# A change to a kernel

A Trainium2 kernel in raw Bass. Each change is traced through the code before it is run; then its result is given, and at the end why.

## The inputs

From the reference program:

~~~python
kernel_name = 'mk_xattn_seq_d1_seqx_r4_c0a098'
~~~

The reference program's inputs, by name, type and shape:

~~~text
x: float32 [2, 1024, 256]
ctx_768: float32 [2, 154, 192]
L0_xattn_ln1_g: float32 [256]
L0_xattn_ln1_b: float32 [256]
L0_xattn_ln2_g: float32 [256]
L0_xattn_ln2_b: float32 [256]
L0_xattn_ln3_g: float32 [256]
L0_xattn_ln3_b: float32 [256]
L0_xattn_sa_wq: float32 [256, 1024]
L0_xattn_sa_wk: float32 [256, 1024]
L0_xattn_sa_wv: float32 [256, 1024]
L0_xattn_sa_wo: float32 [1024, 256]
L0_xattn_sa_bo: float32 [256]
L0_xattn_ca_wq: float32 [256, 1024]
L0_xattn_ca_wk: float32 [192, 1024]
L0_xattn_ca_wv: float32 [192, 1024]
L0_xattn_ca_wo: float32 [1024, 256]
L0_xattn_ca_bo: float32 [256]
L0_xattn_ff_w1: float32 [256, 2048]
L0_xattn_ff_b1: float32 [2048]
L0_xattn_ff_w2: float32 [1024, 256]
L0_xattn_ff_b2: float32 [256]
~~~

## The kernel

This version passes the check below. Parts that the changes do not touch are left out, as marked.

~~~python
from contextlib import ExitStack
import concourse.bass as bass
from concourse import mybir
F32 = mybir.dt.float32
F32R = mybir.dt.float32r
ALU = mybir.AluOpType
ACT = mybir.ActivationFunctionType
AX = mybir.AxisListType
BATCH, SEQ, DM = 2, 1024, 256
DC, TC = 192, 154
HEADS, DH = 16, 64
DA = HEADS * DH
DFF = 1024
ROWS = BATCH * SEQ
P = 128
KD = DM // P
KC, PC = 2, DC // 2
HALF = 512
NBLK = ROWS // HALF
PAIRS = HEADS // 2
NPAIR = BATCH * PAIRS
EPS = 1e-5
SCALE = DH ** -0.5
class Plan:
    def __init__(self, own):
        self.own = own
        self.keys = SEQ if own else TC
        self.ks = P if own else TC // 2
        self.kt = self.keys // self.ks
        self.units = 2 * self.kt
        self.kin = KD if own else KC
        self.pin = P if own else PC
        self.kcols = [(c, min(HALF, self.keys - c)) for c in range(0, self.keys, HALF)]
        self.khalf = len(self.kcols)
        self.prep = (["K"] * self.khalf + ["Q"] * 2 + ["V"] * self.khalf + ["T"] * self.khalf + ["M"] * 2)
        self.nprep = len(self.prep)
        self.nsplit = self.khalf + 2
        self.at = {"K": 0, "Q": self.khalf, "V": self.khalf + 2, "T": 2 * self.khalf + 2, "M": 3 * self.khalf + 2}
        self.tiles = 16 * self.khalf if own else 8
        self.steps = self.order_own() if own else self.order_context()
    def order_own(self):
        nxt = {0: [("K", 0)], 1: [("K", 1)], 2: [("Q", 0)], 3: [("Q", 1)], 6: [("V", 0)], 7: [("V", 1)],
               8: [("T", 0)], 9: [("T", 1)], 12: [("M", 0)]}
        n = 0
        for u in range(5, 15):
            upto = (16 * (u - 4) + 4) // 5
            nxt.setdefault(u, [])
            nxt[u] += [("X", t) for t in range(n, upto)]
            n = upto
            if u == 9:
                nxt[u].append(("C", 0))
            if u == 14:
                nxt[u].append(("C", 1))
        out = []
        for u in range(self.units):
            if u == 0:
                out += [("M", "cur", 1), ("O", "cur", 0)]
            out.append(("S", "cur", u))
            out.append(("P", "prev", self.units - 1) if u == 0 else ("P", "cur", u - 1))
            out += {2: [("D", "prev", 1)], 4: [("Y", "prev", (1, 0))], 5: [("Y", "prev", (1, 1))],
                    10: [("D", "cur", 0)], 12: [("Y", "cur", (0, 0))], 13: [("Y", "cur", (0, 1))]}.get(u, [])
            out += [(kind, "next", a) for kind, a in nxt.get(u, [])]
            if u == 8:
                out.append(("W", "after", 0))
        return out
    def order_context(self):
        X = lambda a, b: [("X", "next", t) for t in range(a, b)]
        return [("M", "cur", 1), ("O", "cur", 0), ("S", "cur", 0), ("P", "prev", 3), ("K", "next", 0), ("Q", "next", 0),
                ("S", "cur", 1), ("P", "cur", 0), ("D", "prev", 1), ("Q", "next", 1), ("V", "next", 0), ("Y", "prev", (1, 0)),
                ("W", "after", 0),
                ("S", "cur", 2), ("P", "cur", 1), ("Y", "prev", (1, 1)), ("T", "next", 0)] + X(0, 4) + [("C", "next", 0),
                ("S", "cur", 3), ("D", "cur", 0), ("P", "cur", 2)] + X(4, 8) + [("C", "next", 1),
                ("Y", "cur", (0, 0)), ("M", "next", 0), ("Y", "cur", (0, 1))]
    def order(self, j, have):
        of = {"prev": j - 1, "cur": j, "next": j + 1, "after": j + 2}
        par = {"prev": 1, "cur": 0, "next": 1, "after": 0}
        return [(kind, of[w], a, par[w]) for kind, w, a in self.steps if w in have]
    def added(self, u):
        return (u // self.kt) * (self.kt - 1) + max(u % self.kt, 1)
SELF, CROSS = Plan(True), Plan(False)
def after(eng, sem, value):
    if not isinstance(value, int) or value > 0:
        eng.wait_ge(sem, value)
def fixed(eng, value):
    return value if isinstance(value, int) else eng.snap(value)
def bodies(eng, plan, emit):
    emit(plan.order(-1, ("next",)), 1, first=True)
    emit(plan.order(0, ("cur", "next", "after")), 0)
    with eng.Fori(1, NPAIR - 2, 2) as j:
        emit(plan.order(j, ("prev", "cur", "next", "after")), 1)
        emit(plan.order(j + 1, ("prev", "cur", "next", "after")), 0)
    emit(plan.order(NPAIR - 1, ("prev", "cur")), 1)
    emit(plan.order(NPAIR, ("prev",)), 0)
def block_kernel(nc, io, out):
    with ExitStack() as ctx:
        sem_names = {}
        def sem(name):
            sem_names[name] = ctx.enter_context(nc.semaphore(name))
            return sem_names[name]
        def sb(name, shape, dt=F32, of=ctx):
            return of.enter_context(nc.sbuf_tensor(name, shape, dt))
        xT = sb("xT", [P, KD, ROWS])
        h_hi = sb("h_hi", [P, KD, ROWS], F32R)
        h_lo = sb("h_lo", [P, KD, ROWS], F32R)
        ident = sb("ident", [P, P])
        ones = sb("ones", [P, DH])
        mean_w = sb("mean_w", [P, P])
        eps = sb("eps", [P, 1])
        NORM_V, FF_V = 3 * KD, 2 * DFF // P
        vecs = sb("vecs", [P, 3 * NORM_V + FF_V])
        vec_rows = sb("vec_rows", [3 * NORM_V + FF_V, P])
        ln_g = lambda L, k: vecs[:, L * NORM_V + k:L * NORM_V + k + 1]
        ln_b = lambda L, k: vecs[:, L * NORM_V + KD + k:L * NORM_V + KD + k + 1]
        out_b = lambda L, k: vecs[:, L * NORM_V + 2 * KD + k:L * NORM_V + 2 * KD + k + 1]
        ff_b1 = lambda f: vecs[:, 3 * NORM_V + f:3 * NORM_V + f + 1]
        psum = ctx.enter_context(nc.psum_tensor("psum", [P, 8, HALF], F32))
        attn = ExitStack()
# ... lines 118 to 124 left out
        wo_lo = [sb(f"wo_lo{b}", [P, DM], F32R, attn) for b in range(2)]
        kk = [sb(f"kk{b}", [P, 2, SEQ], F32R, attn) for b in range(2)]
        kl = [sb(f"kl{b}", [P, 2, SEQ], F32R, attn) for b in range(2)]
        qq = [sb(f"qq{b}", [P, 2, SEQ], F32R, attn) for b in range(2)]
        qm = [sb(f"qm{b}", [P, 2, SEQ], F32R, attn) for b in range(2)]
        val = [sb(f"val{b}", [P, SELF.kt, P], F32, attn) for b in range(2)]
        m_part = sb("m_part", [P, 2, 2, 4, 2], F32, attn)
        m_cols = [sb(f"m_cols{b}", [P, P], F32, attn) for b in range(2)]
# ... lines 133 to 136 left out
        valT = sb("valT", [P, 2, HALF], F32, late)
        probs = [sb(f"probs{b}", [P, 2, HALF], F32, late) for b in range(4)]
        acc = [sb(f"acc{b}", [P, 2, HALF], F32, late) for b in range(2)]
        recip = sb("recip", [P, HALF], F32, late)
# ... lines 141 to 145 left out
        x_in = sb("x_in", [P, ROWS // P, DM], F32, norm)
        c_in = sb("c_in", [CROSS.ks, BATCH * CROSS.kt, DC], F32, norm)
        cen = [sb(f"cen{b}", [P, KD, HALF], F32, norm) for b in range(2)]
        sq = [sb(f"sq{b}", [P, KD, HALF], F32, norm) for b in range(2)]
# ... lines 150 to 156 left out
        KF = DFF // P
# ... lines 158 to 191 left out
        def names(pre):
            return {n: sem(f"{pre}_{n}") for n in (
                "w_loaded", "w_hi", "w_lo", "wo_loaded", "wo_hi", "wo_lo", "prep_ready", "prep_free", "split_hi",
                "moved", "x_ready", "x_read", "m_cols", "m_moved0", "m_moved1", "s_ready", "exp_done", "pv_done", "acc_done",
                "fold_ready", "fold_free", "norm_done", "o_hi", "o_lo")}
        sems = {SELF: names("self"), CROSS: names("cross")}
# ... lines 198 to 211 left out
        W = {SELF: (io["sa_wq"], io["sa_wk"], io["sa_wv"], io["sa_wo"]),
             CROSS: (io["ca_wq"], io["ca_wk"], io["ca_wv"], io["ca_wo"])}
        SRC = {SELF: (h_hi, h_lo), CROSS: (c_hi, c_lo)}
        SC, PV, MX, PREP, FOLD = 0, 2, 4, 6, 7
        def cols(start, n):
            return bass.ds(start, n)
        block = ctx.enter_context(nc.Block())
        @block.sync
        def _(sp):
            for n in range(NBLK):
                t = HALF // P
                sp.dma_start(x_in[:, n * t:(n + 1) * t, :],
                             io["x"].rearrange("b (t p) d -> p (b t) d", p=P)[:, n * t:(n + 1) * t, :]).then_inc(s_x[n], 16)
            sp.dma_start(c_in[:], io["ctx"].rearrange("b (t p) d -> p (b t) d", p=CROSS.ks)).then_inc(s_ctx, 16)
            for i, (g, b, nb) in enumerate((("ln1_g", "ln1_b", "sa_bo"), ("ln2_g", "ln2_b", "ca_bo"), ("ln3_g", "ln3_b", "ff_b2"))):
                for v, name in enumerate((g, b, nb)):
# ... lines 228 to 230 left out
            def attention(plan, h_count):
                S = sems[plan]
                wq, wk, wv, wo = W[plan]
                def load_w(J):
                    p0 = fixed(sp, (J % PAIRS) * P)
                    after(sp, S["w_lo"], J)
                    for i, w in enumerate((wq, wk, wv)):
                        n, kin = (P, KD) if i == 0 else (plan.pin, plan.kin)
                        sp.dma_start(w_raw[0:n, i, 0:kin, :],
                                     w.rearrange("(k p) c -> p k c", p=n)[:, :, cols(p0, P)]).then_inc(S["w_loaded"], 16)
                def emit(steps, par, first=False):
                    if first:
                        if plan is SELF:
                            load_w(0)
# ... lines 245 to 248 left out
                    for kind, J, a, dp in steps:
                        b = par ^ dp
                        g = plan.nprep * J + plan.at.get(kind, 0)
                        if kind == "W":
                            load_w(J)
# ... lines 254 to 257 left out
                        elif kind in ("K", "Q"):
                            split = fixed(sp, g + a + 1)
                            if kind == "K" and a == 0:
                                after(sp, S["s_ready"], 2 * plan.units * (J - 1))
                            sp.wait_ge(S["prep_free"], split)
                            s = a if kind == "K" else 2 + a
                            c0, n = plan.kcols[a] if kind == "K" else (a * HALF, HALF)
                            both, single, lo = (kk[b], kl[b], None) if kind == "K" else (qq[b], qm[b], 1)
                            own, other = slice(0, DH), slice(DH, P)
                            for h in range(2):
# ... lines 268 to 274 left out
                        elif kind == "M":
                            sp.wait_ge(S["prep_free"], g + a + 1)
                            for h in range(2):
                                row = DH if h == 0 else 0
                                sp.dma_start(qm[b][row:row + 1, h, a * HALF:(a + 1) * HALF].rearrange("o (t c) -> o t c", t=4).bitcast(F32),
                                             m_rows[a][4 * h:4 * h + 4, :].bitcast(F32)).then_inc(S[f"m_moved{a}"], 16)
                bodies(sp, plan, emit)
# ... lines 282 to 295 left out
        def _(pe):
            def bank(n, width=HALF):
                return psum[:, n, 0:width]
            pe.wait_ge(s_const, 1)
            for n in range(NBLK):
# ... lines 301 to 310 left out
            for k in range(KC):
                for t in range(BATCH * CROSS.kt):
                    mm = pe.transpose(psum[0:PC, 6 + k, t * CROSS.ks:(t + 1) * CROSS.ks],
                                      c_in[:, t, k * PC:(k + 1) * PC], ident[0:CROSS.ks, 0:CROSS.ks])
                mm.then_inc(s_ct_ready, 1)
            def normalise(L):
# ... lines 317 to 319 left out
                else:
                    S = sems[SELF if L == 1 else CROSS]
# ... lines 322 to 333 left out
            def attention(plan, h_count):
                S = sems[plan]
                src_hi, src_lo = SRC[plan]
                def project(which, src, kin, pin, c0, n):
                    hi, lo = src
                    for k in range(kin):
                        a_hi, a_lo = w_hi[0:pin, which, k, :], w_lo[0:pin, which, k, :]
                        x_hi, x_lo = hi[0:pin, k, cols(c0, n)], lo[0:pin, k, cols(c0, n)]
                        for m, (w, x) in enumerate(((a_hi, x_hi), (a_hi, x_lo), (a_lo, x_hi))):
                            mm = pe.matmul(bank(PREP, n), w, x, start=(k == 0 and m == 0), stop=(k == kin - 1 and m == 2))
                    return mm
                def emit(steps, par, first=False):
                    if first:
                        pe.wait_ge(s_h, h_count)
                        pe.wait_ge(s_const_v, 3)
                        if plan is CROSS:
                            pe.wait_ge(s_ct, KC)
                    for kind, J, a, dp in steps:
                        b = par ^ dp
                        g = plan.nprep * J + plan.at.get(kind, 0)
                        if kind in "KQV":
                            if kind == "K" and a == 0:
                                pe.wait_ge(S["w_lo"], J + 1)
                            after(pe, S["prep_free"], g + a)
                            if kind == "Q":
                                mm = project(0, (h_hi, h_lo), KD, P, (J // PAIRS) * SEQ + a * HALF, HALF)
                            else:
                                c0, n = plan.kcols[a]
                                mm = project(1 if kind == "K" else 2, (src_hi, src_lo), plan.kin, plan.pin,
                                             (J // PAIRS) * plan.keys + c0, n)
                            mm.then_inc(S["prep_ready"], 1)
                        elif kind == "T":
                            pe.wait_ge(S["prep_free"], g + a)
                            n = plan.kt // plan.khalf
                            for t in range(n):
                                mm = pe.transpose(psum[0:plan.ks, PREP, t * P:(t + 1) * P],
                                                  valT[:, a, t * plan.ks:(t + 1) * plan.ks], ident[:])
                            mm.then_inc(S["prep_ready"], 1)
                        elif kind == "X":
                            n = plan.tiles * J + a
                            if a == 0:
                                pe.wait_ge(S["moved"], 96 * plan.nsplit * (J + 1))
                            after(pe, S["x_read"], n - 1)
                            if plan.khalf == 2:
                                half, h, t, kh = a // 16, a // 2 % 2, a // 4 % 4, a % 2
                                q0 = half * HALF + t * P
                                mm = pe.matmul(bank(MX + a % 2), qq[b][:, h, q0:q0 + P], kk[b][:, h, kh * HALF:(kh + 1) * HALF],
                                               start=True, stop=True)
                            else:
                                for h in range(2):
                                    mm = pe.matmul(psum[:, MX + a % 2, h * plan.keys:(h + 1) * plan.keys],
                                                   qq[b][:, h, a * P:(a + 1) * P], kk[b][:, h, 0:plan.keys], start=True, stop=True)
                            mm.then_inc(S["x_ready"], 1)
                        elif kind == "M":
                            pe.wait_ge(S["m_cols"], 2 * J + a + 1)
                            pe.wait_ge(S["prep_free"], g + a)
                            pe.transpose(psum[:, PREP, 0:P], m_cols[a][:], ident[:]).then_inc(S["prep_ready"], 1)
                        elif kind == "S":
                            half, kt = a // plan.kt, a % plan.kt
                            if kt == 0:
                                pe.wait_ge(S[f"m_moved{half}"], 32 * (J + 1))
                            ks = slice(kt * plan.ks, (kt + 1) * plan.ks)
                            qs = slice(half * HALF, (half + 1) * HALF)
                            for h in range(2):
                                after(pe, S["exp_done"], 2 * plan.units * J + 2 * a + h - 1)
                                pe.matmul(psum[0:plan.ks, SC + h, :], kk[b][:, h, ks], qq[b][:, h, qs], start=True, stop=False)
                                pe.matmul(psum[0:plan.ks, SC + h, :], kl[b][:, h, ks], qm[b][:, h, qs],
                                          start=False, stop=True).then_inc(S["s_ready"], 1)
                        elif kind == "P":
                            half, kt = a // plan.kt, a % plan.kt
                            if kt == 0:
                                after(pe, S["norm_done"], 2 * J + half - 1)
                            pe.wait_ge(S["exp_done"], 2 * plan.units * J + 2 * a + 2)
                            for h in range(2):
                                d = slice(h * DH, (h + 1) * DH)
                                mm = pe.matmul(psum[d, PV + half, :], val[b][0:plan.ks, kt, d], probs[a % 4][0:plan.ks, h, :],
                                               start=(kt == 0), stop=(kt == plan.kt - 1))
                            mm.then_inc(S["pv_done"], 1)
                        elif kind == "D":
                            pe.wait_ge(S["acc_done"], (plan.kt - 1) * (2 * J + a + 1))
                            after(pe, S["fold_free"], 6 * J + 3 * a)
                            for h in range(2):
                                mm = pe.matmul(psum[h * DH:(h + 1) * DH, FOLD, :], ones[0:plan.ks, :], acc[a][0:plan.ks, h, :],
                                               start=True, stop=True)
                            mm.then_inc(S["fold_ready"], 1)
                        elif kind == "Y":
                            half, m = a
                            if m == 0:
                                pe.wait_ge(S["o_lo"], 2 * J + half + 1)
                                pe.wait_ge(S["wo_lo"], J + 1)
                            pe.wait_ge(S["fold_free"], 6 * J + 3 * half + 1 + m)
                            mc = slice(m * P, (m + 1) * P)
                            pe.matmul(bank(FOLD), wo_hi[b][:, mc], o_hi[:], start=True, stop=False)
                            pe.matmul(bank(FOLD), wo_hi[b][:, mc], o_lo[:], start=False, stop=False)
                            pe.matmul(bank(FOLD), wo_lo[b][:, mc], o_hi[:], start=False, stop=True).then_inc(S["fold_ready"], 1)
                bodies(pe, plan, emit)
            def feed_forward():
                def turn(n):
                    pe.wait_ge(s_yT, n + 1)
                    after(pe, s_rows, 2 * n)
                    for t in range(4):
                        for m in range(KD):
                            mm = pe.transpose(psum[:, 6 + t // 2, (t % 2) * DM + m * P:(t % 2) * DM + (m + 1) * P],
                                              yT[:, m, t * P:(t + 1) * P], ident[:])
                        if t % 2:
                            mm.then_inc(s_turn, 1)
                def down(n, f):
                    q = KF * n + f
                    if f == 0:
                        after(pe, s_yT, n)
                    pe.wait_ge(s_hid_lo, q + 1)
                    for m in range(KD):
                        mc = slice(m * P, (m + 1) * P)
                        for i, (w, x) in enumerate(((w2_hi, hid_hi), (w2_hi, hid_lo), (w2_lo, hid_hi))):
                            mm = pe.matmul(bank(4 + m), w[:, f, mc], x[:, f % 2, :], start=(f == 0 and i == 0),
                                           stop=(f == KF - 1 and i == 2))
                    mm.then_inc(s_y, 1)
                def one(n, tail):
                    for f in range(KF):
                        q = KF * n + f
                        for c, bk, ready, read in ((DFF + f * P, 2 + f % 2, s_gate, s_gel), (f * P, f % 2, s_lin, s_hid)):
                            after(pe, read, q - 1)
                            for k in range(KD):
                                for i, (w, x) in enumerate(((w1_hi, h_hi), (w1_hi, h_lo), (w1_lo, h_hi))):
                                    mm = pe.matmul(bank(bk), w[:, k, c:c + P], x[:, k, cols(n * HALF, HALF)],
                                                   start=(k == 0 and i == 0), stop=(k == KD - 1 and i == 2))
                            mm.then_inc(ready, 1)
                        if f:
                            down(n, f - 1)
                        if f == 2 and tail:
                            turn(n - 1)
                    down(n, KF - 1)
                pe.wait_ge(s_w1_lo, 3)
                pe.wait_ge(s_h, 3 * NBLK)
                one(0, False)
                with pe.Fori(1, NBLK) as n:
                    one(n, True)
                turn(NBLK - 1)
            normalise(0)
# ... lines 473 to 478 left out
        def _(dve):
# ... lines 480 to 482 left out
            for b in range(2):
                dve.memset(m_cols[b][:], 0.0)
                dve.memset(qm[b][:].bitcast(F32), 0.0)
                dve.memset(kl[b][:].bitcast(F32), 0.0).then_inc(s_klz, 1)
                dve.wait_ge(s_klz, b + 1)
                dve.memset(kl[b][DH:DH + 1, 0, :].bitcast(F32), -1.0)
                dve.memset(kl[b][0:1, 1, :].bitcast(F32), -1.0).then_inc(s_const_v, 1)
            for n in range(NBLK):
                for k in range(KD):
# ... lines 492 to 529 left out
            def attention(plan, h_count):
                S = sems[plan]
                def emit(steps, par, first=False):
                    if first:
                        dve.wait_ge(s_h, h_count)
                        dve.wait_ge(s_bias, 2 * h_count)
                    for kind, J, a, dp in steps:
                        g = plan.nprep * J + plan.at.get(kind, 0)
                        if kind in "KQ":
                            s = a if kind == "K" else 2 + a
# ... lines 540 to 543 left out
                        elif kind == "X":
                            dve.wait_ge(S["x_ready"], plan.tiles * J + a + 1)
                            if plan.khalf == 2:
                                half, h, t, kh = a // 16, a // 2 % 2, a // 4 % 4, a % 2
                                dve.tensor_reduce(m_part[:, half, h, t, kh:kh + 1], psum[:, MX + a % 2, :], AX.X,
                                                  ALU.max).then_inc(S["x_read"], 1)
                            else:
# ... lines 551 to 561 left out
                        elif kind == "D":
# ... lines 563 to 565 left out
                            dve.wait_ge(S["fold_free"], f)
                            dve.wait_ge(S["pv_done"], plan.units * J + plan.kt * (a + 1))
                            after(dve, S["o_lo"], 2 * J + a)
                            dve.tensor_tensor(oT[:], psum[:, PV + a, :], recip[:], ALU.mult).then_inc(S["norm_done"], 1)
                        elif kind == "Y":
                            half, m = a
                            dve.wait_ge(S["fold_ready"], 6 * J + 3 * half + 2 + m)
                            x = xT[:, m, cols((J // PAIRS) * SEQ + half * HALF, HALF)]
                            dve.tensor_tensor(x, x, psum[:, FOLD, :], ALU.add).then_inc(S["fold_free"], 1)
                bodies(dve, plan, emit)
            def feed_forward():
# ... lines 577 to 582 left out
                def lo(n, f):
                    q = KF * n + f
                    dve.wait_ge(s_hid_hi, q + 1)
                    dve.tensor_tensor(hid_lo[:, f % 2, :], hid[:, f % 2, :], hid_hi[:, f % 2, :], ALU.subtract).then_inc(s_hid_lo, 1)
                def one(n):
                    for f in range(KF):
                        q = KF * n + f
                        dve.wait_ge(s_gel, q + 1)
                        dve.wait_ge(s_lin, q + 1)
                        if f >= 2 or not isinstance(n, int):
                            after(dve, s_hid_lo, q - 1)
                        dve.scalar_tensor_tensor(hid[:, f % 2, :], psum[:, f % 2, :], ff_b1(f), gel[:, f % 2, :],
# ... lines 595 to 611 left out
        def _(act):
# ... lines 613 to 626 left out
                        act.wait_ge(s_aff, KD * (NBLK * L + 2 * i + u + 1))
                        act.activation(h_hi[:, :, cols((2 * i + u) * HALF, HALF)], sq[u][:], ACT.Copy).then_inc(s_hhi, 1)
            def attention(plan, h_count):
                S = sems[plan]
                def split_w(J):
                    act.wait_ge(S["w_loaded"], 48 * (J + 1))
                    after(act, S["prep_ready"], plan.nprep * (J - 1) + plan.at["T"])
                    if plan is SELF:
                        act.activation(w_hi[:], w_raw[:], ACT.Copy).then_inc(S["w_hi"], 1)
                    else:
                        act.activation(w_hi[:, 0, :, :], w_raw[:, 0, :, :], ACT.Copy).then_inc(S["w_hi"], 1)
                        act.activation(w_hi[0:PC, 1:3, :, :], w_raw[0:PC, 1:3, :, :], ACT.Copy).then_inc(S["w_hi"], 1)
                def emit(steps, par, first=False):
                    if first:
                        split_w(0)
                    for kind, J, a, dp in steps:
                        b = par ^ dp
                        g = plan.nprep * J + plan.at.get(kind, 0)
                        if kind == "W":
                            split_w(J)
                        elif kind == "O":
                            act.wait_ge(S["wo_loaded"], 16 * (J + 1))
                            after(act, S["fold_ready"], 6 * (J - 1))
                            act.activation(wo_hi[b][:], wo_raw[:], ACT.Copy).then_inc(S["wo_hi"], 1)
                        elif kind in "KQ":
                            s = a if kind == "K" else 2 + a
                            n = plan.kcols[a][1] if kind == "K" else HALF
                            act.wait_ge(S["prep_ready"], g + a + 1)
                            if a == 0:
                                after(act, S["moved"], 96 * plan.nsplit * J)
                            act.activation(split_hi[:, s, 0:n], psum[:, PREP, 0:n], ACT.Copy).then_inc(S["split_hi"], 1)
                        elif kind == "V":
                            act.wait_ge(S["prep_ready"], g + a + 1)
                            n = plan.kcols[a][1]
                            act.activation(valT[:, a, 0:n], psum[:, PREP, 0:n], ACT.Copy).then_inc(S["prep_free"], 1)
                        elif kind == "T":
                            act.wait_ge(S["prep_ready"], g + a + 1)
                            n = plan.kt // plan.khalf
                            act.activation(val[b][0:plan.ks, a * n:(a + 1) * n, :],
                                           psum[0:plan.ks, PREP, 0:n * P].rearrange("p (t d) -> p t d", t=n),
                                           ACT.Copy).then_inc(S["prep_free"], 1)
                        elif kind == "S":
                            for h in range(2):
                                if h == 0:
                                    after(act, S["pv_done"], plan.units * J + a - 3)
                                    back = a - 4
                                    if back < 0:
                                        back += plan.units
                                        after(act, S["acc_done"], 2 * (plan.kt - 1) * (J - 1) + plan.added(back))
                                    else:
                                        after(act, S["acc_done"], 2 * (plan.kt - 1) * J + plan.added(back))
                                act.wait_ge(S["s_ready"], 2 * plan.units * J + 2 * a + h + 1)
                                act.activation(probs[a % 4][0:plan.ks, h, :], psum[0:plan.ks, SC + h, :], ACT.Exp,
                                               scale=SCALE).then_inc(S["exp_done"], 1)
                        elif kind == "D":
                            act.wait_ge(S["norm_done"], 2 * J + a + 1)
                            after(act, S["fold_ready"], 6 * J + 3 * a)
                            act.activation(o_hi[:], oT[:], ACT.Copy).then_inc(S["o_hi"], 1)
                def emit_w1(steps, par, first=False):
                    emit(steps, par, first)
                    if first:
                        split_w(1)
                bodies(act, plan, emit_w1)
            def feed_forward():
                act.wait_ge(s_vecs, 1)
                act.wait_ge(s_w1[0], 16)
                act.activation(w1_hi[:, 0, :], w1_raw[:, 0, :], ACT.Copy).then_inc(s_w1_hi, 1)
                act.wait_ge(s_w1[1], 16)
                act.activation(w1_hi[:, 1, :], w1_raw[:, 1, :], ACT.Copy).then_inc(s_w1_hi, 1)
                act.wait_ge(s_w1[2], 16)
                act.activation(w2_hi[:], w2_raw[:], ACT.Copy).then_inc(s_w1_hi, 1)
                def hi(n, f):
                    q = KF * n + f
                    act.wait_ge(s_hid, q + 1)
                    after(act, s_y, q - 1)
                    act.activation(hid_hi[:, f % 2, :], hid[:, f % 2, :], ACT.Copy).then_inc(s_hid_hi, 1)
                def store(n):
                    for r in range(2):
                        act.wait_ge(s_turn, 2 * n + r + 1)
                        after(act, s_out, 32 * n)
                        act.activation(rows_out[:, 2 * r:2 * r + 2, :],
                                       psum[:, 6 + r, :].rearrange("p (t d) -> p t d", t=2), ACT.Copy).then_inc(s_rows, 1)
                def one(n, tail):
                    for f in range(KF):
                        q = KF * n + f
                        act.wait_ge(s_gate, q + 1)
                        after(act, s_hid, q - 1)
                        act.activation(gel[:, f % 2, :], psum[:, 2 + f % 2, :], ACT.Gelu,
                                       bias=ff_b1(KF + f)).then_inc(s_gel, 1)
                        if f:
                            hi(n, f - 1)
                        if f == 3 and tail:
                            store(n - 1)
                    hi(n, KF - 1)
                one(0, False)
                with act.Fori(1, NBLK) as n:
                    one(n, True)
                store(NBLK - 1)
            normalise(0)
            attention(SELF, NBLK)
            normalise(1)
            attention(CROSS, 2 * NBLK)
            normalise(2)
            feed_forward()
        @block.gpsimd
        def _(pool):
            pool.memset(ident[:], 0.0).then_inc(s_identz, 1)
            pool.wait_ge(s_identz, 1)
            pool.affine_select(out=ident[:], in_=ident[:], compare_op=ALU.not_equal, fill=1.0, base=0,
                               pattern=[[-1, P]], channel_multiplier=1).then_inc(s_const, 1)
            def attention(plan, h_count):
                S = sems[plan]
                def split_w(J):
                    if plan is SELF:
                        pool.wait_ge(S["w_hi"], J + 1)
                        pool.tensor_tensor(w_lo[:], w_raw[:], w_hi[:], ALU.subtract).then_inc(S["w_lo"], 1)
                    else:
                        pool.wait_ge(S["w_hi"], 2 * J + 2)
                        pool.tensor_tensor(w_lo[:, 0, :, :], w_raw[:, 0, :, :], w_hi[:, 0, :, :], ALU.subtract)
                        pool.tensor_tensor(w_lo[0:PC, 1:3, :, :], w_raw[0:PC, 1:3, :, :], w_hi[0:PC, 1:3, :, :],
                                           ALU.subtract).then_inc(S["w_lo"], 1)
                def emit(steps, par, first=False):
                    if first:
                        split_w(0)
                    for kind, J, a, dp in steps:
                        b = par ^ dp
                        if kind == "W":
                            split_w(J)
                        elif kind == "O":
                            pool.wait_ge(S["wo_hi"], J + 1)
                            pool.tensor_tensor(wo_lo[b][:], wo_raw[:], wo_hi[b][:], ALU.subtract).then_inc(S["wo_lo"], 1)
                        elif kind == "S":
                            half, kt = a // plan.kt, a % plan.kt
                            if kt == 0:
                                continue
                            now, last = probs[a % 4][0:plan.ks], probs[(a - 1) % 4][0:plan.ks]
                            total = acc[half][0:plan.ks]
                            if kt == 1:
                                after(pool, S["fold_ready"], 6 * (J - 1) + 3 * half + 1)
                            else:
                                pool.wait_ge(S["acc_done"], 2 * (plan.kt - 1) * J + plan.added(a) - 1)
                            pool.wait_ge(S["exp_done"], 2 * plan.units * J + 2 * a + 2)
                            pool.tensor_tensor(total, last if kt == 1 else total, now, ALU.add).then_inc(S["acc_done"], 1)
                        elif kind == "D":
                            pool.wait_ge(S["o_hi"], 2 * J + a + 1)
                            pool.tensor_tensor(o_lo[:], oT[:], o_hi[:], ALU.subtract).then_inc(S["o_lo"], 1)
                def emit_w1(steps, par, first=False):
                    emit(steps, par, first)
                    if first:
                        split_w(1)
                bodies(pool, plan, emit_w1)
            attention(SELF, NBLK)
            attention(CROSS, 2 * NBLK)
_NAMES = {"x": "x", "ctx_768": "ctx"}
_PREFIX = "L0_xattn_"
_INS = ["x", "ctx_768"] + [_PREFIX + n for n in (
    "ln1_g", "ln1_b", "ln2_g", "ln2_b", "ln3_g", "ln3_b", "sa_wq", "sa_wk", "sa_wv", "sa_wo", "sa_bo",
    "ca_wq", "ca_wk", "ca_wv", "ca_wo", "ca_bo", "ff_w1", "ff_b1", "ff_w2", "ff_b2")]
def kernel(**inputs):
    import numpy as _np
    import concourse.bacc as _bacc
    from concourse import mybir as _mybir
    from concourse.bass_utils import run_bass_kernel_spmd as _run
    nc = _bacc.Bacc("TRN2", target_bir_lowering=False, num_devices=1)
    arrays, io = {}, {}
    for name in _INS:
        a = _np.ascontiguousarray(inputs[name])
        arrays[f"in_{name}"] = a
        io[_NAMES.get(name, name.removeprefix(_PREFIX))] = nc.dram_tensor(
            f"in_{name}", a.shape, _mybir.dt.from_np(a.dtype), kind="ExternalInput").ap()
    out = nc.dram_tensor("out", (BATCH, SEQ, DM), _mybir.dt.float32, kind="ExternalOutput").ap()
    block_kernel(nc, io, out)
    r = _run(nc, [arrays], core_ids=[0])
    return r.results[0]["out"]
~~~

## The check

Each version is built for the chip and then run in the instruction-level simulator with its race detector on. The run must end, and the outputs must be finite and agree with the reference within bounds. A version can fail by a data race, a semaphore race, a deadlock, NaN or inf, wrong values, a read of memory that it has not written, or a refusal by the build. The simulator fills memory that was never written with NaN and refuses most reads of bytes that still belong to an earlier tile. The race detector takes semaphore waits and drains, with what follows from them, as order. Queue order serves between TensorE's matmuls and transposes, except in the row-tile case below; on another engine it does not order a compute instruction's write after an earlier compute instruction's read, whatever the distance. It also counts as data races, when nothing orders them, two engines on one PSUM bank and 32-partition quadrant, reads included; two matmuls from different row tiles of one tiling mode into one bank and quadrant; and two Pool instructions in which different Q7 cores both read or both write the same 16 partitions, the cores being counted from each operand's start partition. A wait on an engine's compute instruction covers its earlier compute instructions. Most reads of SBUF or PSUM bytes last written under another tensor's name are refused, padding included.

## Change 1, to the kernel above

~~~diff
--- before.py
+++ after.py
@@ -39,38 +39,28 @@
         self.tiles = 16 * self.khalf if own else 8
         self.steps = self.order_own() if own else self.order_context()
     def order_own(self):
-        nxt = {0: [("K", 0)], 1: [("K", 1)], 2: [("Q", 0)], 3: [("Q", 1)], 6: [("V", 0)], 7: [("V", 1)],
-               8: [("T", 0)], 9: [("T", 1)], 12: [("M", 0)]}
-        n = 0
-        for u in range(5, 15):
-            upto = (16 * (u - 4) + 4) // 5
-            nxt.setdefault(u, [])
-            nxt[u] += [("X", t) for t in range(n, upto)]
-            n = upto
-            if u == 9:
-                nxt[u].append(("C", 0))
-            if u == 14:
-                nxt[u].append(("C", 1))
+        first = {0: [("M", "cur", 1), ("O", "cur", 0)]}
+        extra = {0: [("K", "next", 0)], 1: [("Y", "prev", (0, 0)), ("K", "next", 1)],
+                 2: [("Y", "prev", (0, 1)), ("Q", "next", 0)], 3: [("Q", "next", 1)],
+                 4: [("D", "prev", 1), ("V", "next", 0)], 5: [("V", "next", 1)], 6: [("T", "next", 0)],
+                 7: [("Y", "prev", (1, 0)), ("T", "next", 1)], 8: [("Y", "prev", (1, 1)), ("W", "after", 0)],
+                 9: [("C", "next", 0)], 11: [("M", "next", 0)], 13: [("C", "next", 1)], 14: [("D", "cur", 0)]}
         out = []
         for u in range(self.units):
-            if u == 0:
-                out += [("M", "cur", 1), ("O", "cur", 0)]
-            out.append(("S", "cur", u))
-            out.append(("P", "prev", self.units - 1) if u == 0 else ("P", "cur", u - 1))
-            out += {2: [("D", "prev", 1)], 4: [("Y", "prev", (1, 0))], 5: [("Y", "prev", (1, 1))],
-                    10: [("D", "cur", 0)], 12: [("Y", "cur", (0, 0))], 13: [("Y", "cur", (0, 1))]}.get(u, [])
-            out += [(kind, "next", a) for kind, a in nxt.get(u, [])]
-            if u == 8:
-                out.append(("W", "after", 0))
+            x = [("X", "next", 4 * (u - 6) + i) for i in range(4)] if 6 <= u < 14 else []
+            out += first.get(u, []) + x[0:1] + [("S", "cur", (u, 0))] + x[1:2] + [("S", "cur", (u, 1))] + x[2:3]
+            out += [("P", "prev", self.units - 1) if u == 0 else ("P", "cur", u - 1)] + x[3:4] + extra.get(u, [])
         return out
     def order_context(self):
-        X = lambda a, b: [("X", "next", t) for t in range(a, b)]
-        return [("M", "cur", 1), ("O", "cur", 0), ("S", "cur", 0), ("P", "prev", 3), ("K", "next", 0), ("Q", "next", 0),
-                ("S", "cur", 1), ("P", "cur", 0), ("D", "prev", 1), ("Q", "next", 1), ("V", "next", 0), ("Y", "prev", (1, 0)),
-                ("W", "after", 0),
-                ("S", "cur", 2), ("P", "cur", 1), ("Y", "prev", (1, 1)), ("T", "next", 0)] + X(0, 4) + [("C", "next", 0),
-                ("S", "cur", 3), ("D", "cur", 0), ("P", "cur", 2)] + X(4, 8) + [("C", "next", 1),
-                ("Y", "cur", (0, 0)), ("M", "next", 0), ("Y", "cur", (0, 1))]
+        def x(t):
+            return [("X", "next", t)]
+        def s(u):
+            return [("S", "cur", (u, 0)), ("S", "cur", (u, 1))]
+        return ([("M", "cur", 1), ("O", "cur", 0)] + s(0) + [("K", "next", 0), ("P", "prev", 3), ("D", "prev", 1), ("Q", "next", 0)]
+                + s(1) + [("V", "next", 0), ("P", "cur", 0), ("Q", "next", 1), ("W", "after", 0)]
+                + s(2) + [("Y", "prev", (1, 0)), ("P", "cur", 1), ("T", "next", 0)] + x(0) + x(1) + [("Y", "prev", (1, 1))]
+                + x(2) + s(3) + [("D", "cur", 0)] + x(3) + [("C", "next", 0)] + x(4) + [("P", "cur", 2)] + x(5)
+                + [("M", "next", 0)] + x(6) + x(7) + [("C", "next", 1), ("Y", "cur", (0, 0)), ("Y", "cur", (0, 1))])
     def order(self, j, have):
         of = {"prev": j - 1, "cur": j, "next": j + 1, "after": j + 2}
         par = {"prev": 1, "cur": 0, "next": 1, "after": 0}
@@ -389,16 +379,16 @@
                             pe.wait_ge(S["prep_free"], g + a)
                             pe.transpose(psum[:, PREP, 0:P], m_cols[a][:], ident[:]).then_inc(S["prep_ready"], 1)
                         elif kind == "S":
-                            half, kt = a // plan.kt, a % plan.kt
-                            if kt == 0:
+                            u, h = a
+                            half, kt = u // plan.kt, u % plan.kt
+                            if kt == 0 and h == 0:
                                 pe.wait_ge(S[f"m_moved{half}"], 32 * (J + 1))
                             ks = slice(kt * plan.ks, (kt + 1) * plan.ks)
                             qs = slice(half * HALF, (half + 1) * HALF)
-                            for h in range(2):
-                                after(pe, S["exp_done"], 2 * plan.units * J + 2 * a + h - 1)
-                                pe.matmul(psum[0:plan.ks, SC + h, :], kk[b][:, h, ks], qq[b][:, h, qs], start=True, stop=False)
-                                pe.matmul(psum[0:plan.ks, SC + h, :], kl[b][:, h, ks], qm[b][:, h, qs],
-                                          start=False, stop=True).then_inc(S["s_ready"], 1)
+                            after(pe, S["exp_done"], 2 * plan.units * J + 2 * u + h - 1)
+                            pe.matmul(psum[0:plan.ks, SC + h, :], kk[b][:, h, ks], qq[b][:, h, qs], start=True, stop=False)
+                            pe.matmul(psum[0:plan.ks, SC + h, :], kl[b][:, h, ks], qm[b][:, h, qs],
+                                      start=False, stop=True).then_inc(S["s_ready"], 1)
                         elif kind == "P":
                             half, kt = a // plan.kt, a % plan.kt
                             if kt == 0:
@@ -666,18 +656,14 @@
                                            psum[0:plan.ks, PREP, 0:n * P].rearrange("p (t d) -> p t d", t=n),
                                            ACT.Copy).then_inc(S["prep_free"], 1)
                         elif kind == "S":
-                            for h in range(2):
-                                if h == 0:
-                                    after(act, S["pv_done"], plan.units * J + a - 3)
-                                    back = a - 4
-                                    if back < 0:
-                                        back += plan.units
-                                        after(act, S["acc_done"], 2 * (plan.kt - 1) * (J - 1) + plan.added(back))
-                                    else:
-                                        after(act, S["acc_done"], 2 * (plan.kt - 1) * J + plan.added(back))
-                                act.wait_ge(S["s_ready"], 2 * plan.units * J + 2 * a + h + 1)
-                                act.activation(probs[a % 4][0:plan.ks, h, :], psum[0:plan.ks, SC + h, :], ACT.Exp,
-                                               scale=SCALE).then_inc(S["exp_done"], 1)
+                            u, h = a
+                            if h == 0:
+                                after(act, S["pv_done"], plan.units * J + u - 3)
+                                pair, back = (J, u - 4) if u >= 4 else (J - 1, u - 4 + plan.units)
+                                after(act, S["acc_done"], 2 * (plan.kt - 1) * pair + plan.added(back))
+                            act.wait_ge(S["s_ready"], 2 * plan.units * J + 2 * u + h + 1)
+                            act.activation(probs[u % 4][0:plan.ks, h, :], psum[0:plan.ks, SC + h, :], ACT.Exp,
+                                           scale=SCALE).then_inc(S["exp_done"], 1)
                         elif kind == "D":
                             act.wait_ge(S["norm_done"], 2 * J + a + 1)
                             after(act, S["fold_ready"], 6 * J + 3 * a)
@@ -756,16 +742,17 @@
                             pool.wait_ge(S["wo_hi"], J + 1)
                             pool.tensor_tensor(wo_lo[b][:], wo_raw[:], wo_hi[b][:], ALU.subtract).then_inc(S["wo_lo"], 1)
                         elif kind == "S":
-                            half, kt = a // plan.kt, a % plan.kt
-                            if kt == 0:
+                            u, h = a
+                            half, kt = u // plan.kt, u % plan.kt
+                            if kt == 0 or h == 0:
                                 continue
-                            now, last = probs[a % 4][0:plan.ks], probs[(a - 1) % 4][0:plan.ks]
+                            now, last = probs[u % 4][0:plan.ks], probs[(u - 1) % 4][0:plan.ks]
                             total = acc[half][0:plan.ks]
                             if kt == 1:
                                 after(pool, S["fold_ready"], 6 * (J - 1) + 3 * half + 1)
                             else:
-                                pool.wait_ge(S["acc_done"], 2 * (plan.kt - 1) * J + plan.added(a) - 1)
-                            pool.wait_ge(S["exp_done"], 2 * plan.units * J + 2 * a + 2)
+                                pool.wait_ge(S["acc_done"], 2 * (plan.kt - 1) * J + plan.added(u) - 1)
+                            pool.wait_ge(S["exp_done"], 2 * plan.units * J + 2 * u + 2)
                             pool.tensor_tensor(total, last if kt == 1 else total, now, ALU.add).then_inc(S["acc_done"], 1)
                         elif kind == "D":
                             pool.wait_ge(S["o_hi"], 2 * J + a + 1)
~~~

### Trace

1. Hunks in order.
   - `order_own`: new schedule. S becomes `(u, h)`, X is spread four per u over u=6..13, `D cur 0` moves to u=14, and the Y(0,·) steps become "prev". It touches the step order on every engine, hence banks SC 0-1, PV 2-3, MX 4-5, PREP 6 and FOLD 7 and their semaphores.
   - `order_context`: new schedule for CROSS, with K, Q, V, T, M, D and Y repositioned.
   - PE "S": unpacks `u, h = a`; one head per step; waits on `exp_done`, `m_moved`.
   - ACT "S": same unpacking; `pv_done`, `acc_done` and `s_ready` waits restated; writes `probs[u % 4]`.
   - Pool "S": skips h=0; accumulates at h=1 into `acc[half]`.

2. S on PE. The old wait was `2*units*J + 2*a + h - 1`; the new one has u for a. For SELF, J=0, u=0, h=0 gives -1 (no wait), and u=1, h=0 gives 1, so exp(0,0) has emptied bank SC. For u=15, h=1 it gives 30, and 30 exps include (14,1), number 30. The `m_moved` wait is kept for the first head only, and queue order carries it to h=1. The lines match the old ones.

3. S on ACT. For u=0, J=1: `pv_done` ≥ 13, so P(12) of the previous pair has read probs[0]. `pair, back = (0, 12)` and added(12)=7+4=11, so `acc_done` ≥ 11 as before. For u=4: pair J, back 0, added 1, which covers the kt=1 addition that reads probs[0]. For negative pairs, `after` drops negative integers. Equivalent.

4. S on Pool. With h=1 the addition waits for `exp_done` 2*units*J+2u+2, so both heads are present. `acc` reuse at kt=1 waits `fold_ready` 6(J-1)+3half+1. In SELF, D(J-1,0) is issued at u=14 of the previous body, and D(J-1,1) at u=4, ahead of S(9). Both increments come earlier on PE, so the wait can be met.

5. Do the FOLD numbers still follow issue order in SELF? Per pair the order is D0 (u=14), Y(0,0) u=1, Y(0,1) u=2, D1 u=4, Y(1,0) u=7, Y(1,1) u=8, and then the next D0 at u=14. That is offsets 0 to 5, as `6*J + 3*a` and `6*J+3*half+1+m` ask. `o_hi` for D1 waits `fold_ready` 6J+3, which Y(0,1) gives before u=4. The last pair gets Y(0,·) in `order(NPAIR, ("prev",))`. `wo_hi[b]` for J waits 6(J-1), all Ys of J-2, the last of them at u=8 of body J-1. Consistent.

6. PV reuse in SELF: P(J, kt=0, half 0) waits `norm_done` ≥ 2J-1, given by D0 of J-1, which DVE issues at u=14 of the previous body. Half 1 starts as P(8) at u=9 and waits 2J, given by D1 at u=4. Both precede.

7. PREP numbers in SELF: `at` is K 0, Q 2, V 4, T 6, M 8. The new order is K0 u=0, K1 u=1, Q0 u=2, Q1 u=3, V0 u=4, V1 u=5, T0 u=6, T1 u=7, M0 u=11, then M1 at u=0 of the next body, ahead of that body's K. Ascending without gaps. X(0) at u=6 waits `moved` 96*4*(J+1); all four K/Q steps stand earlier on each engine. C0 at u=9 follows X(15), C1 at u=13 follows X(31), and M0 at u=11 follows C0. The C lines are left out, but its place after its X steps is kept. W at u=8 follows V1 at u=5, as ACT's `prep_ready` wait needs.

8. Can DVE and PE block each other through X in SELF? PE X(a) waits for the read of X(a-2). DVE reaches Y(1,0) at u=7 only after X(4..7), while PE issues those four and then the Y. PE's Y needs `o_lo` 2J+2, from Pool's D1 at u=4, which needs ACT's D1 at u=4 and DVE's D1, which needs `pv_done` of P(15) at u=0. None of these stands behind u=7. No cycle.

9. PREP numbers in CROSS. `keys` = 154, so `khalf` = 1, `nprep` = 7, and `at` = K 0, Q 1, V 3, T 4, M 5; Q has two steps (1 and 2). `self.prep` and `self.at` are untouched. The old order was K, Q0, Q1, V. The new list reads `[("K", "next", 0), ("P", "prev", 3), ("D", "prev", 1), ("Q", "next", 0)] + s(1) + [("V", "next", 0), ("P", "cur", 0), ("Q", "next", 1), ...`. V now precedes Q1. Does every wait still count correctly?

10. First CROSS call, `emit(plan.order(-1, ("next",)), 1, first=True)`, J=0, filtered order: K0, Q0, V0, Q1, T0, X... On PE, `after(pe, S["prep_free"], g + a)`:
    - K0: g+a = 0, no wait. `prep_ready` 1.
    - Q0: g+a = 1, met once K's bank is freed. `prep_ready` 2.
    - V0: g+a = 3. Only K0 and Q0 have been projected, so `prep_free` can be at most 2.
    - Q1: g+a = 2, but it stands behind V0 in PE's program.

11. Could `prep_free` reach 3 otherwise? The DVE K/Q lines (540-543) are left out, but sync's `split = fixed(sp, g + a + 1)` waits for one count per step, and Q0's PE wait of 1 after K0 agrees. ACT adds one at V: `act.wait_ge(S["prep_ready"], g + a + 1)` with g+a+1 = 4, while `prep_ready` is 2. ACT therefore also stops at V0, before its own Q1. The fourth `prep_ready` would need both V0 and Q1 from PE, and PE's V0 needs the third `prep_free`. The loop is closed whatever the timing.

12. Do other CROSS positions rescue it? D(1), Y(1,0), Y(1,1), D cur 0, Y(0,0), Y(0,1) keep FOLD ascending, and M follows T. None of the D and Y steps frees PREP, T and M stand behind V0, and in the first call "prev" and "cur" steps are filtered out. The `names("cross")` semaphores are separate, so SELF's counts cannot help.

13. Ranking: the S rewrite and the SELF schedule show no fault in the printed lines, so the run should go through self-attention. The first CROSS preparation then stops on every schedule, with PE at V0 waiting for `prep_free` 3 and ACT at V0 waiting for `prep_ready` 4. Lines left out in `attention` could hide an earlier race, but nothing printed points to one. The forecast is a hang.

Verdict before the run: it deadlocks (chance of passing: 3 in 100).

### Result

The version deadlocked.

~~~text
DeadlockException: Deadlock detected!
simulate(): machine quiescent with 63 timeline(s) still parked — deadlock:
  core 0 I-2296: parked on SemWait { wait: SyncWait { sync_type: semaphore, id: 159, ant_name: Some("cross_prep_free"), wait_mode: sem_ge_imm, wait_value: Some(3), wait_reg: None }, receive_overhead_ns: 29 }
  core 0 I-2316: parked on 
~~~

## Trying a fix

Step 10 found this fault: the parked `cross_prep_free` wait for 3 on I-2296 is PE's at V0, with Q1 behind it. The I-2316 line is cut. `order_context` must list Q1 before V, as `at` numbers them; exchanging the two entries suffices and keeps V before W.

~~~diff
--- before.py
+++ after.py
@@ -58,5 +58,5 @@
             return [("S", "cur", (u, 0)), ("S", "cur", (u, 1))]
         return ([("M", "cur", 1), ("O", "cur", 0)] + s(0) + [("K", "next", 0), ("P", "prev", 3), ("D", "prev", 1), ("Q", "next", 0)]
-                + s(1) + [("V", "next", 0), ("P", "cur", 0), ("Q", "next", 1), ("W", "after", 0)]
+                + s(1) + [("Q", "next", 1), ("P", "cur", 0), ("V", "next", 0), ("W", "after", 0)]
                 + s(2) + [("Y", "prev", (1, 0)), ("P", "cur", 1), ("T", "next", 0)] + x(0) + x(1) + [("Y", "prev", (1, 1))]
                 + x(2) + s(3) + [("D", "cur", 0)] + x(3) + [("C", "next", 0)] + x(4) + [("P", "cur", 2)] + x(5)
~~~

PREP now runs K0, Q0, Q1, V0, T0, M0, M1, so each wait counts only earlier steps. V still precedes W, whose ACT wait asks for four projections. FOLD stays ascending from D0 to Y(1,1), C0 follows X(3), and C1 follows X(7). The cross-attention pair loop has not run yet, so a race resting on left-out DVE or sync lines could still show; the printed waits suggest none. Chance of passing: 88 in 100.

The patched version passed the check.

The run confirms that the exchange clears the wait for 3 in the simulator; the patched version was not run on a chip. It cures the fault and adds no wait: only V's place before `P(cur, 0)` is given up. The cause's "is PE's at V0" is too firm: sync's Q1 wait, `fixed(sp, g + a + 1)`, is also 3 there, and the message names no engine. The try's "each wait counts only earlier steps" holds for PE's `g + a` waits; the `g + a + 1` waits of sync and ACT also count the step itself, whose work another engine does first. No other printed list breaks the turn order.

## Why change 1 failed

The rule comes from the code: an engine cannot pass a wait whose count needs an instruction that stands behind it in that engine's own stream. The passing kernel had the same wait lines; its `order_context` put Q1 before V, so the turns from `Plan.at` and the issue order agreed. A chip would hang as well (not run), since each engine takes its own stream in order.

The trace in hindsight. Steps 9 to 11 decided the case, and they hold when recounted. Step 11 relied on left-out DVE lines for who frees the bank after K and Q, and inferred one count per step from sync's wait; the result agrees. Step 7 placed the left-out C steps by position only.

The patched version keeps the SELF schedule and the S rewrite and passed, so the simulator met no fault in those parts, though no run tested those hunks alone.

To carry over. When a schedule list is reordered while waits take their values from fixed turn numbers, list the steps that raise each semaphore in their new order, for every plan and for the first call as well as the repeated body, and check that no wait needs a step that stands behind it in its own engine's stream.
